# A change to a kernel

A Trainium2 kernel in Tile. Each change is traced through the code before it is run; then its result is given, and at the end why.

## The inputs

The reference program's inputs, by name, type and shape:

~~~text
L0_attn_x: float32 [16, 256, 128]
L0_attn_W_in: float32 [128, 256]
L0_attn_conv_x_w: float32 [4, 1, 128]
L0_attn_conv_x_b: float32 [128]
L0_attn_conv_z_w: float32 [4, 1, 128]
L0_attn_conv_z_b: float32 [128]
L0_attn_W_xdbl: float32 [128, 96]
L0_attn_W_dt: float32 [64, 128]
L0_attn_inv_dt: float32 [128]
L0_attn_D: float32 [128]
L0_attn_W_out: float32 [256, 128]
L0_attn_b_out: float32 [128]
L0_ffn_Wqkv: float32 [6, 128, 3072]
L0_ffn_q_scale: float32 [6, 64]
L0_ffn_k_scale: float32 [6, 64]
L0_ffn_Wo: float32 [6, 1024, 128]
L0_ffn_ln_g: float32 [6, 128]
L0_ffn_ln_b: float32 [6, 128]
L0_ffn_W1: float32 [6, 128, 682]
L0_ffn_b1: float32 [6, 682]
L0_ffn_W2: float32 [6, 341, 128]
L0_ffn_b2: float32 [6, 128]
~~~

## The kernel

This version passes the check below.

~~~python
from contextlib import ExitStack
import concourse.bass as bass
import concourse.tile as tile
from concourse import mybir
from concourse._compat import with_exitstack
from concourse.masks import make_identity
FP = mybir.dt.float32
BF = mybir.dt.bfloat16
I32 = mybir.dt.int32
AF = mybir.ActivationFunctionType
ALU = mybir.AluOpType
AX = mybir.AxisListType
B, L, DM = 16, 256, 128
NT = B * L
DEPTH = 6
H, DH, W = 16, 64, 32
NP = H // 2
DI = 341
CH = [(0, 128), (128, 128), (256, DI - 256)]
NS, DTR = 16, 64
G = 512
NG = NT // G
NB = L // 128
VW = DH + 1
@with_exitstack
def tile_kernel(ctx: ExitStack, tc: tile.TileContext, a, out):
    nc = tc.nc
    PSUM = bass.MemoryType.PSUM
    const = ctx.enter_context(tc.tile_pool(name="const", bufs=1))
    wts = ctx.enter_context(tc.tile_pool(name="wts", bufs=1))
    p = ctx.enter_context(tc.tile_pool(name="at", bufs=1))
    ff = ctx.enter_context(tc.tile_pool(name="ff", bufs=1))
    mb = ctx.enter_context(tc.tile_pool(name="mb", bufs=1))
    far = ctx.enter_context(tc.tile_pool(name="far", bufs=2, space=bass.MemoryType.DRAM))
    pst = ctx.enter_context(tc.tile_pool(name="pst", bufs=1, space=PSUM))
    psz = ctx.enter_context(tc.tile_pool(name="psz", bufs=2, space=PSUM))
    def pair(name, which):
        return pst.tile([128, 1024], FP, name=name, tag=which)
    def bank(name):
        return psz.tile([128, G], FP, name=name, tag="z")
    xT = const.tile([128, B, L + 1], FP, name="xT")
    nc.gpsimd.memset(xT[64:128, :, 0:1], 0.0)
    halves = ((slice(0, 64), 0), (slice(64, 128), 1))
    x_rows = a["x"].rearrange("(n p) d -> p n d", p=128)
    out_rows = out.rearrange("(n p) d -> p n d", p=128)
    ident = const.tile([128, 128], FP, name="ident")
    make_identity(nc, ident)
    mhalf = const.tile([128, 4], FP, name="mhalf")
    nc.gpsimd.memset(mhalf, -0.5)
    mask_f = p.tile([128, 3, 64], FP, name="mask_f")
    nc.gpsimd.dma_start(out=mask_f, in_=a["mask"])
    mask = const.tile([128, 3, 64], BF, name="mask")
    nc.vector.tensor_copy(mask, mask_f)
    ident_h = const.tile([128, 128], BF, name="ident_h")
    nc.vector.tensor_copy(ident_h, ident)
    rot = const.tile([128, NB, 4, DH], FP, name="rot")
    nc.gpsimd.dma_start(out=rot, in_=a["rot"])
    lnp = const.tile([128, 2, DEPTH], FP, name="lnp")
    nc.gpsimd.dma_start(out=lnp, in_=a["ln"])
    b1 = const.tile([128, DEPTH, 6], FP, name="b1")
    nc.gpsimd.dma_start(out=b1, in_=a["b1"])
    b2 = const.tile([128, DEPTH], FP, name="b2")
    nc.gpsimd.dma_start(out=b2, in_=a["b2"])
    w_in = const.tile([128, 2 * DM], FP, name="w_in")
    nc.gpsimd.dma_start(out=w_in, in_=a["W_in"])
    w_xd = const.tile([128, DTR + 2 * NS], FP, name="w_xd")
    nc.gpsimd.dma_start(out=w_xd, in_=a["W_xdbl"])
    w_dt = const.tile([DTR, DM], FP, name="w_dt")
    nc.gpsimd.dma_start(out=w_dt, in_=a["W_dt"])
    w_out = const.tile([128, 2, DM], FP, name="w_out")
    nc.gpsimd.dma_start(out=w_out, in_=a["W_out"].rearrange("(c p) m -> p c m", p=128))
    mp = const.tile([128, 13], FP, name="mp")
    nc.gpsimd.dma_start(out=mp, in_=a["mp"])
    wqkv_of, wo_of, ffw_of, tab_of = {}, {}, {}, {}
    def load_wqkv(layer, i):
        w = wts.tile([128, H * DH], FP, name=f"wqkv{i}")
        nc.sync.dma_start(out=w, in_=a["Wqkv"][layer, :, i * 1024 : (i + 1) * 1024])
        wqkv_of[layer, i] = w
    def load_wo(layer):
        wo = wts.tile([128, NP, DM], FP, name="wo", bufs=2)
        nc.sync.dma_start(out=wo, in_=a["Wo"][layer].rearrange("(c p) m -> p c m", p=128))
        wo_of[layer] = wo
    def load_ffn_weights(layer):
        w1 = wts.tile([128, 2 * DI], FP, name="w1")
        nc.sync.dma_start(out=w1, in_=a["W1"][layer])
        w2 = wts.tile([128, 3, DM], FP, name="w2")
        for c, (c0, n) in enumerate(CH):
            nc.sync.dma_start(out=w2[0:n, c, :], in_=a["W2"][layer, c0 : c0 + n, :])
        ffw_of[layer] = w1, w2
    def load_tab(layer):
        qks = wts.tile([128, 4 * DH], FP, name="qks", bufs=2)
        nc.gpsimd.dma_start(out=qks, in_=a["qks"][layer].partition_broadcast(128))
        tab = wts.tile([128, NB, 4 * DH], FP, name="tab", bufs=2)
        nc.vector.tensor_tensor(
            tab,
            rot.rearrange("p n f d -> p n (f d)"),
            qks.unsqueeze(1).to_broadcast([128, NB, 4 * DH]),
            ALU.mult,
        )
        tab_of[layer] = tab
    def bn_rows(pool, mv, xt, which):
        for i in which:
            st = pool.tile([128, 6], FP, name="st", bufs=2)
            nc.vector.bn_stats(st, xt[:, i, :])
            nc.vector.bn_aggr(mv[:, i, :], st)
    def row_rstd(pool, mv):
        rstd = pool.tile([128, 4], FP, name="rstd", bufs=2)
        nc.vector.tensor_scalar_add(rstd, mv[:, :, 1], 1e-5)
        nc.gpsimd.tensor_tensor(rstd, rstd, mhalf, ALU.pow)
        return rstd
    def row_stats(pool, xt):
        mv = pool.tile([128, 4, 2], FP, name="mv", bufs=2)
        bn_rows(pool, mv, xt, range(4))
        return mv, row_rstd(pool, mv)
    def normed(pool, to, xt, mv, rstd):
        shift = pool.tile([128, 4], FP, name="shift", bufs=2)
        nc.vector.scalar_tensor_tensor(shift, mv[:, :, 0], -1.0, rstd, ALU.mult, ALU.mult)
        for i in range(4):
            nc.scalar.activation(
                to[:, i, :], xt[:, i, :], AF.Identity,
                bias=shift[:, i : i + 1], scale=rstd[:, i : i + 1],
            )
    def turned(xt, name):
        pt = bank(name)
        for i in range(4):
            nc.tensor.transpose(pt[:, i * 128 : (i + 1) * 128], xt[:, i, :], ident)
        return pt
    def load_rows(pool, g, name, tag=None):
        xt = pool.tile([128, 4, DM], FP, name=name, tag=tag or name)
        nc.sync.dma_start(out=xt, in_=x_rows[:, 4 * g : 4 * g + 4, :])
        return xt
    def first_norm(g):
        xt = load_rows(ff, g, "xt")
        normed(ff, xt, xt, *row_stats(ff, xt))
        pt = turned(xt, "pt1")
        for hh, o in halves:
            nc.scalar.copy(
                xT[hh, 2 * g : 2 * g + 2, o : o + L], pt[hh].rearrange("p (s t) -> p s t", s=2)
            )
    s_of = {}
    def before_scan(g, to):
        xt = load_rows(mb, g, "xt_", "pad")
        yield
        mv = mb.tile([128, 4, 2], FP, name="mv", bufs=2)
        bn_rows(mb, mv, xt, range(2))
        yield
        bn_rows(mb, mv, xt, range(2, 4))
        stats = mv, row_rstd(mb, mv)
        yield
        normed(mb, xt, xt, *stats)
        yield
        pt = turned(xt, "pt1")
        xg = mb.tile([128, G], FP, name="xg", tag="q")
        nc.scalar.copy(xg, pt)
        yield
        cvs = []
        for half in range(2):
            pz = bank("pz")
            nc.tensor.matmul(
                pz, w_in[:, half * 128 : (half + 1) * 128], xg, start=True, stop=True
            )
            pad = mb.tile([128, 2, L + 3], FP, name="pad", tag="pad")
            nc.gpsimd.memset(pad[:, :, 0:1], 0.0)
            nc.gpsimd.memset(pad[:, :, L + 1 : L + 3], 0.0)
            nc.scalar.copy(pad[:, :, 1 : L + 1], pz.rearrange("p (s t) -> p s t", s=2))
            yield
            cv = mb.tile([128, 2, L], FP, name=f"cv{half}")
            k0 = 5 * half
            nc.vector.tensor_scalar(
                cv, pad[:, :, 0:L], mp[:, k0 : k0 + 1], mp[:, k0 + 4 : k0 + 5],
                ALU.mult, ALU.add,
            )
            for k in range(1, 4):
                nc.vector.scalar_tensor_tensor(
                    cv, pad[:, :, k : k + L], mp[:, k0 + k : k0 + k + 1], cv,
                    ALU.mult, ALU.add,
                )
                if k == 1:
                    yield
            cvs.append(cv.rearrange("p s t -> p (s t)"))
            yield
        for cv in cvs:
            nc.scalar.activation(cv, cv, AF.Silu)
        u, z = cvs
        to["z"] = far.tile([128, G], FP, name="z")
        nc.sync.dma_start(out=to["z"], in_=z)
        yield
        pl = bank("pl")
        nc.tensor.matmul(pl[0 : DTR + 2 * NS], w_xd, u, start=True, stop=True)
        low = mb.tile([DTR + 2 * NS, G], FP, name="low", tag="w")
        nc.scalar.copy(low, pl[0 : DTR + 2 * NS])
        rows = to["rows"] = far.tile([2, NS, G], FP, name="rows")
        nc.sync.dma_start(
            out=rows.rearrange("r n t -> (r n) t"), in_=low[DTR : DTR + 2 * NS]
        )
        yield
        pd = bank("pd")
        nc.tensor.matmul(pd, w_dt, low[0:DTR], start=True, stop=True)
        delta = v = mb.tile([128, G], FP, name="v", bufs=2)
        nc.vector.tensor_scalar(v, pd, mp[:, 10:11], mp[:, 10:11], ALU.add, ALU.add)
        e = mb.tile([128, G], FP, name="e")
        nc.scalar.activation(e, v, AF.Abs)
        nc.scalar.activation(e, e, AF.Exp, scale=-1.0)
        yield
        w = mb.tile([128, G], FP, name="w", tag="w")
        nc.vector.tensor_scalar_add(w, e, 2.0)
        nc.vector.reciprocal(w[:, 0:L], w[:, 0:L])
        yield
        nc.vector.reciprocal(w[:, L:G], w[:, L:G])
        nc.gpsimd.tensor_tensor(w, w, e, ALU.mult)
        w2_ = e
        nc.gpsimd.tensor_tensor(w2_, w, w, ALU.mult)
        yield
        q = mb.tile([128, G], FP, name="q", tag="q")
        nc.vector.tensor_scalar_mul(q, w2_, 1.0 / 17.0)
        for k in range(7, 0, -1):
            nc.vector.scalar_tensor_tensor(q, q, 1.0 / (2 * k + 1), w2_, ALU.add, ALU.mult)
            if k in (5, 3):
                yield
        yield
        nc.vector.scalar_tensor_tensor(q, q, 1.0, w, ALU.add, ALU.mult)
        nc.vector.tensor_scalar_max(v, v, 0.0)
        nc.vector.scalar_tensor_tensor(delta, q, 2.0, v, ALU.mult, ALU.add)
        yield
        du = mb.tile([128, G], FP, name="du", bufs=2)
        nc.vector.tensor_tensor(du, delta, u, ALU.mult)
        nc.gpsimd.memset(delta[:, L : L + 1], 1e30)
        y = mb.tile([128, G], FP, name="y", bufs=2)
        nc.vector.tensor_scalar_mul(y, u, mp[:, 11:12])
        to.update(delta=delta, du=du, y=y)
        yield
    def states(g, of):
        rows, delta, du, y = of["rows"], of["delta"], of["du"], of["y"]
        bc, dA, hs = {}, {}, {}
        for n in range(-2, NS + 1):
            if n + 2 < NS:
                bc[n + 2] = mb.tile([128, 2, G], FP, name="bc", bufs=3)
                nc.sync.dma_start(out=bc[n + 2], in_=rows[:, n + 2, :].partition_broadcast(128))
            if 0 <= n - 1:
                nc.gpsimd.tensor_tensor(hs[n - 1], bc[n - 1][:, 1, :], hs[n - 1], ALU.mult)
                nc.gpsimd.tensor_tensor(y, y, hs[n - 1], ALU.add)
            if 0 <= n < NS:
                hs[n] = mb.tile([128, G], FP, name="hs", bufs=2)
                nc.vector.tensor_tensor_scan(
                    hs[n], dA[n], bc[n][:, 0, :], 0.0, ALU.mult, ALU.add
                )
            if 0 <= n + 1 < NS:
                dA[n + 1] = mb.tile([128, G], FP, name="dA", bufs=2)
                nc.scalar.activation(dA[n + 1], delta, AF.Exp, scale=-float(n + 2))
                nc.gpsimd.tensor_tensor(
                    bc[n + 1][:, 0, :], bc[n + 1][:, 0, :], du, ALU.mult
                )
            if n == NS - 1:
                z = of["zt"] = mb.tile([128, G], FP, name="z", tag="pad")
                nc.sync.dma_start(out=z, in_=of["z"])
            yield
        po = bank("po")
        nc.tensor.matmul(po, w_out[:, 0, :], y, start=True, stop=False)
        nc.tensor.matmul(po, w_out[:, 1, :], of["zt"], start=False, stop=True)
        nc.scalar.activation(y, po, AF.Identity, bias=mp[:, 12:13])
        s_of[g] = far.tile([128, G], FP, name="s", bufs=NG)
        nc.sync.dma_start(out=s_of[g], in_=y)
        yield
    def feed_forward(layer, g):
        if g == 0:
            load_ffn_weights(layer)
        w1, w2 = ffw_of[layer]
        yield
        yield
        pt = bank("pt1")
        for i in range(4):
            c0 = (i % NB) * 128
            nc.tensor.transpose(
                pt[:, i * 128 : (i + 1) * 128], xT[:, 2 * g + i // NB, c0 : c0 + 128], ident
            )
        pt = pt.rearrange("p (n d) -> p n d", n=4)
        stats = row_stats(ff, pt)
        yield
        xt = ff.tile([128, 4, DM], FP, name="xt")
        normed(ff, xt, pt, *stats)
        yield
        yield
        pt = turned(xt, "pt1")
        xn = ff.tile([128, G], FP, name="xn")
        nc.scalar.activation(
            xn, pt, AF.Identity,
            bias=lnp[:, 1, layer : layer + 1], scale=lnp[:, 0, layer : layer + 1],
        )
        yield
        yield
        yield
        u = ff.tile([128, 3, G], FP, name="u")
        for c, (c0, n) in enumerate(CH):
            ph = pair("ph", "cab"[c])
            for i in range(2):
                nc.tensor.matmul(
                    ph[0:n, i * G : (i + 1) * G],
                    w1[:, i * DI + c0 : i * DI + c0 + n],
                    xn,
                    start=True,
                    stop=True,
                )
            gl = ff.tile([128, G], FP, name="gl", bufs=2)
            nc.scalar.activation(
                gl[0:n], ph[0:n, G : 2 * G], AF.Gelu, bias=b1[0:n, layer, 3 + c : 4 + c]
            )
            nc.vector.scalar_tensor_tensor(
                u[0:n, c, :],
                ph[0:n, 0:G],
                b1[0:n, layer, c : c + 1],
                gl[0:n],
                ALU.add,
                ALU.mult,
            )
        yield
        yield
        po = bank("po")
        for c, (c0, n) in enumerate(CH):
            nc.tensor.matmul(po, w2[0:n, c, :], u[0:n, c, :], start=(c == 0), stop=(c == 2))
        for hh, o in halves:
            res = xT[hh, 2 * g : 2 * g + 2, o : o + L]
            nc.vector.scalar_tensor_tensor(
                res,
                po[hh].rearrange("p (s t) -> p s t", s=2),
                b2[hh, layer : layer + 1],
                res,
                ALU.add,
                ALU.add,
            )
        if layer == DEPTH - 1:
            ending.append(g)
        yield
    def end(g):
        xr = load_rows(ff, g, "xr")
        sT = ff.tile([128, G], FP, name="sT")
        nc.sync.dma_start(out=sT, in_=s_of[g])
        sg = ff.tile([128, 2, L], FP, name="xn")
        for hh, o in halves:
            nc.scalar.activation(sg[hh], xT[hh, 2 * g : 2 * g + 2, o : o + L], AF.Silu)
        sg = sg.rearrange("p s t -> p (s t)")
        nc.vector.tensor_tensor(sg, sg, sT, ALU.mult)
        pt = bank("pt1")
        for i in range(4):
            cc = slice(i * 128, (i + 1) * 128)
            nc.tensor.transpose(pt[:, cc], sg[:, cc], ident)
        nc.vector.tensor_tensor(xr, pt.rearrange("p (n d) -> p n d", n=4), xr, ALU.add)
        nc.sync.dma_start(out=out_rows[:, 4 * g : 4 * g + 4, :], in_=xr)
    BL = B * NB
    blocks = [dict(layer=n // BL, s=n % BL // NB, blk=n % NB) for n in range(DEPTH * BL)]
    vts = [const.tile([128, 2, NP, VW], FP, name=f"vt{i}") for i in range(NB)]
    v2s = [const.tile([128, 4, NP * VW], FP, name=f"v2{i}") for i in range(NB)]
    kTs = [const.tile([128, NP, W + L], FP, name=f"kT{i}") for i in range(2)]
    for t in vts:
        nc.gpsimd.memset(t[:, :, :, DH : DH + 1], 1.0)
    for o in (0, 64):
        nc.gpsimd.memset(v2s[0][o : o + W, 0, :], 0.0)
    for t in kTs:
        nc.gpsimd.memset(t[:, :, 0:W], 0.0)
    def product(n, i, pq):
        b = blocks[n]
        layer, s, blk = b["layer"], b["s"], b["blk"]
        if n % BL == 0:
            load_wqkv(layer, i)
        wq = wqkv_of[layer, i]
        xb = xT[:, s, blk * 128 : (blk + 1) * 128]
        for c in range(2):
            cc = slice(c * 512, (c + 1) * 512)
            nc.tensor.matmul(pq[:, cc], xb, wq[:, cc], start=True, stop=True)
        return pq
    def project(n, i):
        pq = blocks[n]["pq"] = product(n, i, pair("pq", "b"))
        sq = p.tile([128, 1024], FP, name="sq", bufs=2)
        nc.scalar.activation(sq, pq, AF.Square)
        blocks[n]["sq"] = sq
    def rotate(n, i):
        b = blocks[n]
        blk, pq = b["blk"], b["pq"]
        tab = tab_of[b["layer"]]
        cos = tab[:, blk, 2 * i * DH : (2 * i + 1) * DH]
        sin = tab[:, blk, (2 * i + 1) * DH : (2 * i + 2) * DH]
        t1 = p.tile([128, 1024], FP, name="t1", bufs=4)
        nc.vector.tensor_tensor(
            t1.rearrange("p (h d) -> p h d", h=H),
            pq.rearrange("p (h d) -> p h d", h=H),
            cos.unsqueeze(1).to_broadcast([128, H, DH]),
            ALU.mult,
        )
        t2 = p.tile([128, 1024], FP, name="t2")
        nc.vector.tensor_tensor(
            t2.rearrange("p (h f d) -> p h f d", h=H, f=2),
            pq.rearrange("p (h f d) -> p h f d", h=H, f=2)[:, :, ::-1, :],
            sin.rearrange("p (f d) -> p f d", f=2)
            .unsqueeze(1)
            .to_broadcast([128, H, 2, DH // 2]),
            ALU.mult,
        )
        nc.gpsimd.tensor_tensor(t1, t1, t2, ALU.add)
        b.setdefault("qk", []).append(t1)
    def values(n):
        b = blocks[n]
        blk = b["blk"]
        pq = product(n, 2, pair("pq", "c"))
        vt = vts[blk]
        nc.scalar.copy(
            vt[:, :, :, 0:DH].rearrange("p r c d -> p c r d"),
            pq.rearrange("p (c r d) -> p c r d", c=NP, r=2),
        )
        vt = vt.rearrange("p r c d -> p r (c d)")
        v2 = v2s[blk]
        for r in range(2):
            o = r * 64
            if blk:
                before = vts[blk - 1].rearrange("p r c d -> p r (c d)")
                nc.sync.dma_start(out=v2[o : o + W, 0, :], in_=before[96:128, r, :])
            nc.sync.dma_start(out=v2[o + W : o + 64, 0, :], in_=vt[0:W, r, :])
            for j in range(1, 4):
                nc.sync.dma_start(
                    out=v2[o : o + 64, j, :], in_=vt[W * (j - 1) : W * (j + 1), r, :]
                )
    def lengths(n, i):
        b = blocks[n]
        if i == 0:
            b["ss"] = p.tile([128, 2 * H], FP, name="ss", bufs=2)
        nc.vector.tensor_reduce(
            b["ss"][:, i * H : (i + 1) * H],
            b["sq"].rearrange("p (h d) -> p h d", h=H),
            AX.X,
            ALU.add,
        )
    def scale(n):
        b = blocks[n]
        ss = b["ss"]
        nc.vector.tensor_scalar_max(ss, ss, 1e-24)
        y = p.tile([128, 2 * H], FP, name="y", bufs=2)
        yi = y.bitcast(I32)
        nc.vector.tensor_scalar(yi, ss.bitcast(I32), 1, None, ALU.logical_shift_right)
        nc.vector.tensor_scalar(yi, yi, -1.0, float(0x5F3759DF), ALU.mult, ALU.add)
        nc.gpsimd.tensor_scalar(ss, ss, -0.5, None, ALU.mult)
        t = p.tile([128, 2 * H], FP, name="t", bufs=2)
        for _ in range(3):
            nc.gpsimd.tensor_tensor(t, y, y, ALU.mult)
            nc.gpsimd.tensor_tensor(t, t, ss, ALU.mult)
            nc.gpsimd.tensor_scalar(t, t, 1.5, None, ALU.add)
            nc.gpsimd.tensor_tensor(y, y, t, ALU.mult)
        for i in range(2):
            t3 = b["qk"][i].rearrange("p (h d) -> p h d", h=H)
            nc.gpsimd.tensor_tensor(
                t3,
                t3,
                y[:, i * H : (i + 1) * H].unsqueeze(2).to_broadcast([128, H, DH]),
                ALU.mult,
            )
    def transposed(to, of, pt):
        for c in range(NP):
            cc = slice(c * 128, (c + 1) * 128)
            nc.tensor.transpose(pt[:, cc], of[:, cc], ident)
        nc.scalar.copy(to, pt.rearrange("p (c t) -> p c t", c=NP))
    def turn(n):
        b = blocks[n]
        blk = b["blk"]
        kT = b["kT"] = kTs[b["s"] % 2]
        qT = b["qT"] = p.tile([128, NP, 128], FP, name="qT")
        transposed(qT, b["qk"][0], pair("pt", "c"))
        transposed(kT[:, :, W + blk * 128 : W + (blk + 1) * 128], b["qk"][1], pair("pt", "a"))
    def score(n):
        b = blocks[n]
        blk, qT, kT = b["blk"], b["qT"], b["kT"]
        pscore = pair("pscore", "c")
        sc4 = pscore.rearrange("p (r c k) -> p r c k", r=2, c=NP)
        for j in range(4):
            for r in range(2):
                jj, ii = slice(j * W, (j + 1) * W), slice((j + r) % 4 * W, ((j + r) % 4 + 1) * W)
                nc.tensor.matmul(
                    sc4[jj, r],
                    ident_h[ii, ii],
                    mask[ii, r if blk == 0 else 2, :].unsqueeze(1).to_broadcast([W, NP, 64]),
                    start=True,
                    stop=False,
                    skip_group_check=True,
                )
        for c in range(NP):
            for j in range(4):
                jj = slice(j * W, (j + 1) * W)
                k0 = blk * 128 + j * W
                for r in range(2):
                    rr = slice(r * 64, (r + 1) * 64)
                    nc.tensor.matmul(
                        sc4[jj, r, c, :],
                        qT[rr, c, jj],
                        kT[rr, c, k0 : k0 + 64],
                        start=False,
                        stop=True,
                        skip_group_check=True,
                    )
        top = p.tile([128, 2, NP], FP, name="top", bufs=2)
        nc.vector.tensor_reduce(
            top.rearrange("p r c -> p (r c)"),
            pscore.rearrange("p (h k) -> p h k", h=H),
            AX.X,
            ALU.max,
        )
        at = b["at"] = p.tile([128, 1024], FP, name="at")
        nc.vector.tensor_tensor(
            at.rearrange("p (c r k) -> p r c k", c=NP, r=2),
            sc4,
            top.unsqueeze(3).to_broadcast([128, 2, NP, 64]),
            ALU.subtract,
        )
    def soften(n):
        at = blocks[n]["at"]
        nc.scalar.activation(at, at, AF.Exp)
    def turn_weights(n):
        b = blocks[n]
        b["aT"] = p.tile([128, NP, 128], FP, name="aT")
        transposed(b["aT"], b["at"], pair("pt", "a"))
    def attend(n):
        b = blocks[n]
        aT, v2 = b["aT"], v2s[b["blk"]]
        b["pav"] = pair("pav", "a").rearrange("p (r x) -> p r x", r=2)[:, :, 0 : 7 * VW]
        b["pav"] = b["pav"].rearrange("p r (c d) -> p r c d", c=7)
        b["pav7"] = [bank("pav7") for r in range(2)]
        for c in (7, 0, 1, 2, 3, 4, 5, 6):
            for j in range(4):
                jj = slice(j * W, (j + 1) * W)
                for r in range(2):
                    rr = slice(r * 64, (r + 1) * 64)
                    nc.tensor.matmul(
                        b["pav7"][r][jj, 0:VW] if c == 7 else b["pav"][jj, r, c, :],
                        aT[rr, c, jj],
                        v2[rr, j, c * VW : (c + 1) * VW],
                        start=True,
                        stop=True,
                    )
    def divide(n):
        b = blocks[n]
        o = b["o"] = p.tile([128, 1024], FP, name="o")
        o4 = o.rearrange("p (c r d) -> p r c d", c=NP, r=2)
        den = p.tile([128, 2, NP], FP, name="den", bufs=2)
        for r in range(2):
            last = b["pav7"][r]
            nc.vector.reciprocal(den[:, r, 7:8], last[:, DH : DH + 1])
            nc.scalar.activation(o4[:, r, 7, :], last[:, 0:DH], AF.Copy, scale=den[:, r, 7:8])
        nc.vector.reciprocal(den[:, :, 0:7].unsqueeze(3), b["pav"][:, :, :, DH : DH + 1])
        nc.vector.tensor_tensor(
            o4[:, :, 0:7, :],
            b["pav"][:, :, :, 0:DH],
            den[:, :, 0:7].unsqueeze(3).to_broadcast([128, 2, 7, DH]),
            ALU.mult,
        )
    def turn_out(n):
        b = blocks[n]
        b["oT"] = p.tile([128, NP, 128], FP, name="oT")
        transposed(b["oT"], b["o"], pair("pt", "a"))
    def close(n):
        b = blocks[n]
        wo = wo_of[b["layer"]]
        pw = bank("pw")
        for c in range(NP):
            nc.tensor.matmul(
                pw[:, 0:128],
                wo[:, c, :],
                b["oT"][:, c, :],
                start=(c == 0),
                stop=(c == NP - 1),
            )
        t0 = b["blk"] * 128
        for hh, o in halves:
            res = xT[hh, b["s"], t0 + o : t0 + o + 128]
            nc.vector.tensor_tensor(res, pw[hh, 0:128], res, ALU.add)
        blocks[n] = None
    feeds, ending = [], []
    def branch():
        to = {}
        for _ in before_scan(0, to):
            yield
        for g in range(NG):
            of, to = to, {}
            two = [states(g, of), before_scan(g + 1, to) if g + 1 < NG else iter(())]
            for _ in range(21):
                for one in two:
                    next(one, None)
                    yield
    scan = branch()
    def feed():
        if feeds:
            try:
                next(feeds[0])
            except StopIteration:
                feeds.pop(0)
    last = DEPTH * BL - 1
    with tc.manual_schedule():
        load_tab(0)
        load_wo(0)
        for g in range(2):
            first_norm(g)
        for n in range(-3, last + 1):
            if 0 <= n + 3 <= 5:
                first_norm(n + 5)
            def do(step, ahead, *args):
                if 0 <= n + ahead <= last:
                    step(n + ahead, *args)
            if n % BL == BL // 2 and n // BL + 1 < DEPTH:
                load_tab(n // BL + 1)
                load_wo(n // BL + 1)
            feed()
            do(lengths, 2, 1)
            do(scale, 2)
            do(turn_weights, 0)
            do(score, 1)
            do(project, 3, 0)
            do(soften, 1)
            do(rotate, 3, 0)
            do(attend, 0)
            do(divide, 0)
            do(lengths, 3, 0)
            do(values, 1)
            next(scan, None)
            feed()
            do(project, 3, 1)
            do(rotate, 3, 1)
            do(turn_out, 0)
            do(turn, 2)
            feed()
            next(scan, None)
            do(close, 0)
            if ending:
                end(ending.pop(0))
            if n >= 0 and n % 4 == 3:
                feeds.append(feed_forward(n // BL, n % BL // 4))
        for _ in scan:
            pass
        while feeds:
            feed()
        for g in ending:
            end(g)
def _constants():
    import numpy as np
    f = np.float32
    row, key = np.arange(128)[:, None] % W, np.arange(64)[None, :]
    seen = (key >= row) & (key <= row + W)
    first = seen & ((np.arange(128)[:, None] >= W) | (key >= W))
    mask = np.stack([first, np.roll(first, W, 0), seen], 1)
    mask = np.where(mask, f(0), f(-1e30)).astype(f)
    half = np.arange(0, DH, 2, dtype=f)
    inv_freq = f(1) / f(10000) ** (half / f(DH))
    t = np.arange(L, dtype=f)
    freqs = t[:, None] * inv_freq[None, :]
    freqs = np.concatenate([freqs, freqs], -1)
    base = (half + f(0.4 * DH)) / f(1.4 * DH)
    power = (t - f(L // 2)) / f(W // 2)
    scale = base[None, :] ** power[:, None]
    scale = np.concatenate([scale, scale], -1)
    cos, sin = np.cos(freqs), np.sin(freqs)
    sin = np.concatenate([-sin[:, : DH // 2], sin[:, DH // 2 :]], -1)
    inv = f(1) / scale
    inv = f(8) * inv
    rot = np.stack([cos * scale, sin * scale, cos * inv, sin * inv], 1).astype(f)
    rot = rot.reshape(NB, 128, 4, DH).transpose(1, 0, 2, 3)
    return np.ascontiguousarray(mask), np.ascontiguousarray(rot)
def _laid_out(i):
    import numpy as np
    def n(name):
        return np.asarray(i[name])
    mask, rot = _constants()
    qs, ks = n("L0_ffn_q_scale"), n("L0_ffn_k_scale")
    def halves_swapped(s):
        return np.concatenate([s[:, DH // 2 :], s[:, : DH // 2]], -1)
    b1 = np.zeros((128, DEPTH, 6), np.float32)
    for part in range(2):
        for c, (c0, m) in enumerate(CH):
            at = part * DI + c0
            b1[:m, :, 3 * part + c] = n("L0_ffn_b1")[:, at : at + m].T
    mp = [n("L0_attn_conv_x_w")[:, 0, :].T, n("L0_attn_conv_x_b")[:, None]]
    mp += [n("L0_attn_conv_z_w")[:, 0, :].T, n("L0_attn_conv_z_b")[:, None]]
    mp += [n(f"L0_attn_{k}")[:, None] for k in ("inv_dt", "D", "b_out")]
    arrays = {
        "x": n("L0_attn_x").reshape(NT, DM),
        "W_in": n("L0_attn_W_in"),
        "W_xdbl": n("L0_attn_W_xdbl"),
        "W_dt": n("L0_attn_W_dt"),
        "W_out": n("L0_attn_W_out"),
        "mp": np.concatenate(mp, 1),
        "Wqkv": n("L0_ffn_Wqkv"),
        "Wo": n("L0_ffn_Wo"),
        "W1": n("L0_ffn_W1"),
        "W2": n("L0_ffn_W2"),
        "qks": np.concatenate([qs, halves_swapped(qs), ks, halves_swapped(ks)], 1),
        "ln": np.stack([n("L0_ffn_ln_g").T, n("L0_ffn_ln_b").T], 1),
        "b1": b1,
        "b2": n("L0_ffn_b2").T,
        "mask": mask,
        "rot": rot,
    }
    return {k: np.ascontiguousarray(v) for k, v in arrays.items()}
def kernel(**inputs):
    import concourse.bacc as bacc
    from concourse.bass_utils import run_bass_kernel_spmd as run
    nc = bacc.Bacc("TRN2", target_bir_lowering=False, num_devices=1)
    arrays = _laid_out(inputs)
    aps = {
        k: nc.dram_tensor(f"in_{k}", v.shape, mybir.dt.from_np(v.dtype), kind="ExternalInput").ap()
        for k, v in arrays.items()
    }
    out = nc.dram_tensor("out", (NT, DM), FP, kind="ExternalOutput").ap()
    with tile.TileContext(nc) as tc:
        tile_kernel(tc, aps, out)
    r = run(nc, [{f"in_{k}": v for k, v in arrays.items()}], core_ids=[0])
    return r.results[0]["out"].reshape(B, L, DM)
~~~

## The check

Each version is built for the chip and then run in the instruction-level simulator with its race detector on. The run must end, and the outputs must be finite and agree with the reference within bounds. A version can fail by a data race, a semaphore race, a deadlock, NaN or inf, wrong values, a read of memory that it has not written, or a refusal by the build. The simulator fills memory that was never written with NaN and refuses most reads of bytes that still belong to an earlier tile. Tile gives a tile its slot at its first write; tiles of one tag take their slots in the order in which the code first writes them, while other ready work may be reordered; a deadlock over slots is found when the kernel is built.

## Change 1, to the kernel above

~~~diff
--- before.py
+++ after.py
@@ -47,35 +47,58 @@
     make_identity(nc, ident)
     mhalf = const.tile([128, 4], FP, name="mhalf")
     nc.gpsimd.memset(mhalf, -0.5)
-    mask_f = p.tile([128, 3, 64], FP, name="mask_f")
-    nc.gpsimd.dma_start(out=mask_f, in_=a["mask"])
-    mask = const.tile([128, 3, 64], BF, name="mask")
-    nc.vector.tensor_copy(mask, mask_f)
-    ident_h = const.tile([128, 128], BF, name="ident_h")
-    nc.vector.tensor_copy(ident_h, ident)
-    rot = const.tile([128, NB, 4, DH], FP, name="rot")
-    nc.gpsimd.dma_start(out=rot, in_=a["rot"])
-    lnp = const.tile([128, 2, DEPTH], FP, name="lnp")
-    nc.gpsimd.dma_start(out=lnp, in_=a["ln"])
-    b1 = const.tile([128, DEPTH, 6], FP, name="b1")
-    nc.gpsimd.dma_start(out=b1, in_=a["b1"])
-    b2 = const.tile([128, DEPTH], FP, name="b2")
-    nc.gpsimd.dma_start(out=b2, in_=a["b2"])
-    w_in = const.tile([128, 2 * DM], FP, name="w_in")
-    nc.gpsimd.dma_start(out=w_in, in_=a["W_in"])
-    w_xd = const.tile([128, DTR + 2 * NS], FP, name="w_xd")
-    nc.gpsimd.dma_start(out=w_xd, in_=a["W_xdbl"])
-    w_dt = const.tile([DTR, DM], FP, name="w_dt")
-    nc.gpsimd.dma_start(out=w_dt, in_=a["W_dt"])
-    w_out = const.tile([128, 2, DM], FP, name="w_out")
-    nc.gpsimd.dma_start(out=w_out, in_=a["W_out"].rearrange("(c p) m -> p c m", p=128))
-    mp = const.tile([128, 13], FP, name="mp")
-    nc.gpsimd.dma_start(out=mp, in_=a["mp"])
-    wqkv_of, wo_of, ffw_of, tab_of = {}, {}, {}, {}
+    def load_rows(pool, g, name, tag=None):
+        xt = pool.tile([128, 4, DM], FP, name=name, tag=tag or name)
+        nc.sync.dma_start(out=xt, in_=x_rows[:, 4 * g : 4 * g + 4, :])
+        return xt
+    wqkv_of, wo_of, ffw_of, qks_of, tab_of = {}, {}, {}, {}, {}
     def load_wqkv(layer, i):
-        w = wts.tile([128, H * DH], FP, name=f"wqkv{i}")
+        w = wts.tile([128, H * DH], FP, name="wqkv", bufs=4)
         nc.sync.dma_start(out=w, in_=a["Wqkv"][layer, :, i * 1024 : (i + 1) * 1024])
         wqkv_of[layer, i] = w
+    def load_qks(layer):
+        qks = wts.tile([128, 4 * DH], FP, name="qks")
+        nc.sync.dma_start(out=qks, in_=a["qks"][layer].partition_broadcast(128))
+        qks_of[layer] = qks
+    first_rows = [load_rows(ff, 0, "xt")]
+    load_wqkv(0, 0)
+    first_rows.append(load_rows(ff, 1, "xn"))
+    load_wqkv(0, 1)
+    load_qks(0)
+    rot = const.tile([128, NB, 4, DH], FP, name="rot")
+    nc.scalar.dma_start(out=rot, in_=a["rot"])
+    mask_f = ff.tile([128, 3, 64], FP, name="mask_f", tag="gl", bufs=2)
+    nc.scalar.dma_start(out=mask_f, in_=a["mask"])
+    mp = const.tile([128, 5], FP, name="mp")
+    w_in = ff.tile([128, 2 * DM], FP, name="w_in", tag="gl", bufs=2)
+    taps = p.tile([128, 4, 2 * DM], FP, name="taps", tag="o")
+    w_xd = const.tile([128, DTR + 2 * NS], FP, name="w_xd")
+    w_dt = const.tile([DTR, DM], FP, name="w_dt")
+    w_out = const.tile([128, 2, DM], FP, name="w_out")
+    lnp = const.tile([128, 2, DEPTH], FP, name="lnp")
+    b1 = const.tile([128, DEPTH, 6], FP, name="b1")
+    b2 = const.tile([128, DEPTH], FP, name="b2")
+    for to, what in (
+        (taps, a["taps"].partition_broadcast(128)),
+        (w_in, a["W_in"]),
+        (mp, a["mp"]),
+        (w_xd, a["W_xdbl"]),
+        (w_dt, a["W_dt"]),
+        (w_out, a["W_out"].rearrange("(c p) m -> p c m", p=128)),
+        (lnp, a["ln"]),
+        (b1, a["b1"]),
+        (b2, a["b2"]),
+    ):
+        nc.scalar.dma_start(out=to, in_=what)
+    mask = const.tile([128, 3, 64], BF, name="mask")
+    ident_h = const.tile([128, 128], BF, name="ident_h")
+    w_conv = const.tile([128, 4, 2 * DM], FP, name="w_conv")
+    def make_constants():
+        nc.vector.tensor_copy(ident_h, ident)
+        nc.vector.tensor_copy(mask, mask_f)
+        nc.vector.tensor_tensor(
+            w_conv, taps, w_in.unsqueeze(1).to_broadcast([128, 4, 2 * DM]), ALU.mult
+        )
     def load_wo(layer):
         wo = wts.tile([128, NP, DM], FP, name="wo", bufs=2)
         nc.sync.dma_start(out=wo, in_=a["Wo"][layer].rearrange("(c p) m -> p c m", p=128))
@@ -87,14 +110,12 @@
         for c, (c0, n) in enumerate(CH):
             nc.sync.dma_start(out=w2[0:n, c, :], in_=a["W2"][layer, c0 : c0 + n, :])
         ffw_of[layer] = w1, w2
-    def load_tab(layer):
-        qks = wts.tile([128, 4 * DH], FP, name="qks", bufs=2)
-        nc.gpsimd.dma_start(out=qks, in_=a["qks"][layer].partition_broadcast(128))
+    def make_tab(layer):
         tab = wts.tile([128, NB, 4 * DH], FP, name="tab", bufs=2)
         nc.vector.tensor_tensor(
             tab,
             rot.rearrange("p n f d -> p n (f d)"),
-            qks.unsqueeze(1).to_broadcast([128, NB, 4 * DH]),
+            qks_of[layer].unsqueeze(1).to_broadcast([128, NB, 4 * DH]),
             ALU.mult,
         )
         tab_of[layer] = tab
@@ -105,79 +126,63 @@
             nc.vector.bn_aggr(mv[:, i, :], st)
     def row_rstd(pool, mv):
         rstd = pool.tile([128, 4], FP, name="rstd", bufs=2)
-        nc.vector.tensor_scalar_add(rstd, mv[:, :, 1], 1e-5)
+        nc.gpsimd.tensor_scalar(rstd, mv[:, :, 1], 1e-5, None, ALU.add)
         nc.gpsimd.tensor_tensor(rstd, rstd, mhalf, ALU.pow)
         return rstd
     def row_stats(pool, xt):
         mv = pool.tile([128, 4, 2], FP, name="mv", bufs=2)
         bn_rows(pool, mv, xt, range(4))
         return mv, row_rstd(pool, mv)
-    def normed(pool, to, xt, mv, rstd):
-        shift = pool.tile([128, 4], FP, name="shift", bufs=2)
-        nc.vector.scalar_tensor_tensor(shift, mv[:, :, 0], -1.0, rstd, ALU.mult, ALU.mult)
+    def normed(to, xt, mv, rstd):
         for i in range(4):
-            nc.scalar.activation(
-                to[:, i, :], xt[:, i, :], AF.Identity,
-                bias=shift[:, i : i + 1], scale=rstd[:, i : i + 1],
+            nc.vector.tensor_scalar(
+                to[:, i, :], xt[:, i, :], mv[:, i, 0:1], rstd[:, i : i + 1],
+                ALU.subtract, ALU.mult,
             )
     def turned(xt, name):
         pt = bank(name)
         for i in range(4):
             nc.tensor.transpose(pt[:, i * 128 : (i + 1) * 128], xt[:, i, :], ident)
         return pt
-    def load_rows(pool, g, name, tag=None):
-        xt = pool.tile([128, 4, DM], FP, name=name, tag=tag or name)
-        nc.sync.dma_start(out=xt, in_=x_rows[:, 4 * g : 4 * g + 4, :])
-        return xt
+    xn_of = {}
     def first_norm(g):
-        xt = load_rows(ff, g, "xt")
-        normed(ff, xt, xt, *row_stats(ff, xt))
+        if len(first_rows) <= g:
+            first_rows.append(load_rows(ff, g, ("xt", "xn")[g % 2]))
+        xt = first_rows[g]
+        yield
+        stats = row_stats(ff, xt)
+        yield
+        normed(xt, xt, *stats)
         pt = turned(xt, "pt1")
+        xn_of[g] = far.tile([128, G], FP, name="xn", bufs=NG)
         for hh, o in halves:
-            nc.scalar.copy(
-                xT[hh, 2 * g : 2 * g + 2, o : o + L], pt[hh].rearrange("p (s t) -> p s t", s=2)
-            )
+            at = xT[hh, 2 * g : 2 * g + 2, o : o + L]
+            nc.scalar.copy(at, pt[hh].rearrange("p (s t) -> p s t", s=2))
+            nc.sync.dma_start(out=xn_of[g][hh].rearrange("p (s t) -> p s t", s=2), in_=at)
+        yield
     s_of = {}
     def before_scan(g, to):
-        xt = load_rows(mb, g, "xt_", "pad")
-        yield
-        mv = mb.tile([128, 4, 2], FP, name="mv", bufs=2)
-        bn_rows(mb, mv, xt, range(2))
-        yield
-        bn_rows(mb, mv, xt, range(2, 4))
-        stats = mv, row_rstd(mb, mv)
-        yield
-        normed(mb, xt, xt, *stats)
-        yield
-        pt = turned(xt, "pt1")
-        xg = mb.tile([128, G], FP, name="xg", tag="q")
-        nc.scalar.copy(xg, pt)
+        pad = mb.tile([128, 2, L + 3], FP, name="pad", tag="pad")
+        nc.gpsimd.memset(pad[:, :, 0:1], 0.0)
+        nc.gpsimd.memset(pad[:, :, L + 1 : L + 3], 0.0)
+        nc.sync.dma_start(
+            out=pad[:, :, 1 : L + 1], in_=xn_of[g].rearrange("p (s t) -> p s t", s=2)
+        )
         yield
         cvs = []
         for half in range(2):
             pz = bank("pz")
-            nc.tensor.matmul(
-                pz, w_in[:, half * 128 : (half + 1) * 128], xg, start=True, stop=True
-            )
-            pad = mb.tile([128, 2, L + 3], FP, name="pad", tag="pad")
-            nc.gpsimd.memset(pad[:, :, 0:1], 0.0)
-            nc.gpsimd.memset(pad[:, :, L + 1 : L + 3], 0.0)
-            nc.scalar.copy(pad[:, :, 1 : L + 1], pz.rearrange("p (s t) -> p s t", s=2))
-            yield
-            cv = mb.tile([128, 2, L], FP, name=f"cv{half}")
-            k0 = 5 * half
-            nc.vector.tensor_scalar(
-                cv, pad[:, :, 0:L], mp[:, k0 : k0 + 1], mp[:, k0 + 4 : k0 + 5],
-                ALU.mult, ALU.add,
-            )
-            for k in range(1, 4):
-                nc.vector.scalar_tensor_tensor(
-                    cv, pad[:, :, k : k + L], mp[:, k0 + k : k0 + k + 1], cv,
-                    ALU.mult, ALU.add,
+            for k in range(4):
+                nc.tensor.matmul(
+                    pz.rearrange("p (s t) -> p s t", s=2),
+                    w_conv[:, k, half * 128 : (half + 1) * 128],
+                    pad[:, :, k : k + L],
+                    start=(k == 0),
+                    stop=(k == 3),
                 )
-                if k == 1:
-                    yield
-            cvs.append(cv.rearrange("p s t -> p (s t)"))
+            cv = mb.tile([128, G], FP, name=f"cv{half}")
+            nc.scalar.activation(cv, pz, AF.Identity, bias=mp[:, half : half + 1])
+            cvs.append(cv)
             yield
         for cv in cvs:
             nc.scalar.activation(cv, cv, AF.Silu)
@@ -197,8 +202,8 @@
         pd = bank("pd")
         nc.tensor.matmul(pd, w_dt, low[0:DTR], start=True, stop=True)
         delta = v = mb.tile([128, G], FP, name="v", bufs=2)
-        nc.vector.tensor_scalar(v, pd, mp[:, 10:11], mp[:, 10:11], ALU.add, ALU.add)
-        e = mb.tile([128, G], FP, name="e")
+        nc.vector.tensor_scalar(v, pd, mp[:, 2:3], mp[:, 2:3], ALU.add, ALU.add)
+        e = mb.tile([128, G], FP, name="e", tag="cv1")
         nc.scalar.activation(e, v, AF.Abs)
         nc.scalar.activation(e, e, AF.Exp, scale=-1.0)
         yield
@@ -226,7 +231,7 @@
         nc.vector.tensor_tensor(du, delta, u, ALU.mult)
         nc.gpsimd.memset(delta[:, L : L + 1], 1e30)
         y = mb.tile([128, G], FP, name="y", bufs=2)
-        nc.vector.tensor_scalar_mul(y, u, mp[:, 11:12])
+        nc.vector.tensor_scalar_mul(y, u, mp[:, 3:4])
         to.update(delta=delta, du=du, y=y)
         yield
     def states(g, of):
@@ -257,7 +262,7 @@
         po = bank("po")
         nc.tensor.matmul(po, w_out[:, 0, :], y, start=True, stop=False)
         nc.tensor.matmul(po, w_out[:, 1, :], of["zt"], start=False, stop=True)
-        nc.scalar.activation(y, po, AF.Identity, bias=mp[:, 12:13])
+        nc.scalar.activation(y, po, AF.Identity, bias=mp[:, 4:5])
         s_of[g] = far.tile([128, G], FP, name="s", bufs=NG)
         nc.sync.dma_start(out=s_of[g], in_=y)
         yield
@@ -277,7 +282,7 @@
         stats = row_stats(ff, pt)
         yield
         xt = ff.tile([128, 4, DM], FP, name="xt")
-        normed(ff, xt, pt, *stats)
+        normed(xt, pt, *stats)
         yield
         yield
         pt = turned(xt, "pt1")
@@ -331,8 +336,8 @@
             ending.append(g)
         yield
     def end(g):
-        xr = load_rows(ff, g, "xr")
-        sT = ff.tile([128, G], FP, name="sT")
+        xr = load_rows(ff, g, "xr", "xt")
+        sT = ff.tile([128, G], FP, name="sT", tag="gl", bufs=2)
         nc.sync.dma_start(out=sT, in_=s_of[g])
         sg = ff.tile([128, 2, L], FP, name="xn")
         for hh, o in halves:
@@ -359,16 +364,16 @@
     def product(n, i, pq):
         b = blocks[n]
         layer, s, blk = b["layer"], b["s"], b["blk"]
-        if n % BL == 0:
-            load_wqkv(layer, i)
         wq = wqkv_of[layer, i]
         xb = xT[:, s, blk * 128 : (blk + 1) * 128]
         for c in range(2):
             cc = slice(c * 512, (c + 1) * 512)
             nc.tensor.matmul(pq[:, cc], xb, wq[:, cc], start=True, stop=True)
+        if n % BL == BL - 1 and i < 2 and layer + 1 < DEPTH:
+            load_wqkv(layer + 1, i + 1)
         return pq
     def project(n, i):
-        pq = blocks[n]["pq"] = product(n, i, pair("pq", "b"))
+        pq = blocks[n]["pq"] = product(n, i, pair("pq", "b" if i == 0 or n >= 3 else "a"))
         sq = p.tile([128, 1024], FP, name="sq", bufs=2)
         nc.scalar.activation(sq, pq, AF.Square)
         blocks[n]["sq"] = sq
@@ -378,7 +383,7 @@
         tab = tab_of[b["layer"]]
         cos = tab[:, blk, 2 * i * DH : (2 * i + 1) * DH]
         sin = tab[:, blk, (2 * i + 1) * DH : (2 * i + 2) * DH]
-        t1 = p.tile([128, 1024], FP, name="t1", bufs=4)
+        t1 = p.tile([128, 1024], FP, name="t1", bufs=6)
         nc.vector.tensor_tensor(
             t1.rearrange("p (h d) -> p h d", h=H),
             pq.rearrange("p (h d) -> p h d", h=H),
@@ -420,34 +425,37 @@
     def lengths(n, i):
         b = blocks[n]
         if i == 0:
-            b["ss"] = p.tile([128, 2 * H], FP, name="ss", bufs=2)
+            b["ss"] = blocks[n - 1]["ss"] if n % 2 else p.tile([128, 4 * H], FP, name="ss", bufs=2)
+        j = 2 * (n % 2) + i
         nc.vector.tensor_reduce(
-            b["ss"][:, i * H : (i + 1) * H],
+            b["ss"][:, j * H : (j + 1) * H],
             b["sq"].rearrange("p (h d) -> p h d", h=H),
             AX.X,
             ALU.add,
         )
-    def scale(n):
-        b = blocks[n]
-        ss = b["ss"]
+    def invert(n):
+        ss = blocks[n]["ss"]
         nc.vector.tensor_scalar_max(ss, ss, 1e-24)
-        y = p.tile([128, 2 * H], FP, name="y", bufs=2)
+        y = p.tile([128, 4 * H], FP, name="y", bufs=2)
         yi = y.bitcast(I32)
         nc.vector.tensor_scalar(yi, ss.bitcast(I32), 1, None, ALU.logical_shift_right)
         nc.vector.tensor_scalar(yi, yi, -1.0, float(0x5F3759DF), ALU.mult, ALU.add)
-        nc.gpsimd.tensor_scalar(ss, ss, -0.5, None, ALU.mult)
-        t = p.tile([128, 2 * H], FP, name="t", bufs=2)
+        t = p.tile([128, 4 * H], FP, name="t", bufs=2)
         for _ in range(3):
             nc.gpsimd.tensor_tensor(t, y, y, ALU.mult)
             nc.gpsimd.tensor_tensor(t, t, ss, ALU.mult)
-            nc.gpsimd.tensor_scalar(t, t, 1.5, None, ALU.add)
+            nc.gpsimd.tensor_scalar(t, t, -0.5, 1.5, ALU.mult, ALU.add)
             nc.gpsimd.tensor_tensor(y, y, t, ALU.mult)
+        blocks[n - 1]["inv"] = blocks[n]["inv"] = y
+    def scale(n):
+        b = blocks[n]
         for i in range(2):
+            j = 2 * (n % 2) + i
             t3 = b["qk"][i].rearrange("p (h d) -> p h d", h=H)
             nc.gpsimd.tensor_tensor(
                 t3,
                 t3,
-                y[:, i * H : (i + 1) * H].unsqueeze(2).to_broadcast([128, H, DH]),
+                b["inv"][:, j * H : (j + 1) * H].unsqueeze(2).to_broadcast([128, H, DH]),
                 ALU.mult,
             )
     def transposed(to, of, pt):
@@ -549,25 +557,28 @@
         )
     def turn_out(n):
         b = blocks[n]
-        b["oT"] = p.tile([128, NP, 128], FP, name="oT")
-        transposed(b["oT"], b["o"], pair("pt", "a"))
+        if b["blk"] == 0:
+            b["oT"] = p.tile([128, NP, L], FP, name="oT")
+        else:
+            b["oT"] = blocks[n - 1]["oT"]
+        t0 = b["blk"] * 128
+        transposed(b["oT"][:, :, t0 : t0 + 128], b["o"], pair("pt", "a"))
     def close(n):
         b = blocks[n]
         wo = wo_of[b["layer"]]
         pw = bank("pw")
         for c in range(NP):
             nc.tensor.matmul(
-                pw[:, 0:128],
+                pw[:, 0:L],
                 wo[:, c, :],
                 b["oT"][:, c, :],
                 start=(c == 0),
                 stop=(c == NP - 1),
             )
-        t0 = b["blk"] * 128
         for hh, o in halves:
-            res = xT[hh, b["s"], t0 + o : t0 + o + 128]
-            nc.vector.tensor_tensor(res, pw[hh, 0:128], res, ALU.add)
-        blocks[n] = None
+            res = xT[hh, b["s"], o : o + L]
+            nc.vector.tensor_tensor(res, pw[hh, 0:L], res, ALU.add)
+        blocks[n - 1] = blocks[n] = None
     feeds, ending = [], []
     def branch():
         to = {}
@@ -576,7 +587,7 @@
         for g in range(NG):
             of, to = to, {}
             two = [states(g, of), before_scan(g + 1, to) if g + 1 < NG else iter(())]
-            for _ in range(21):
+            for _ in range(NS + 4):
                 for one in two:
                     next(one, None)
                     yield
@@ -589,40 +600,54 @@
                 feeds.pop(0)
     last = DEPTH * BL - 1
     with tc.manual_schedule():
-        load_tab(0)
+        norms = [first_norm(0), first_norm(1)]
+        for _ in range(3):
+            next(norms[0])
+        make_constants()
+        make_tab(0)
+        load_wqkv(0, 2)
         load_wo(0)
-        for g in range(2):
-            first_norm(g)
-        for n in range(-3, last + 1):
-            if 0 <= n + 3 <= 5:
-                first_norm(n + 5)
+        for n in range(-4, last + 1):
+            for g in range(2, NG):
+                if n == 3 * g - 8:
+                    norms.append(first_norm(g))
             def do(step, ahead, *args):
                 if 0 <= n + ahead <= last:
                     step(n + ahead, *args)
-            if n % BL == BL // 2 and n // BL + 1 < DEPTH:
-                load_tab(n // BL + 1)
-                load_wo(n // BL + 1)
+            layer = n // BL + 1
+            if 0 < layer < DEPTH:
+                if n % BL == BL // 2:
+                    load_wqkv(layer, 0)
+                    load_wo(layer)
+                    load_qks(layer)
+                elif n % BL == BL // 2 + 4:
+                    make_tab(layer)
             feed()
-            do(lengths, 2, 1)
+            do(lengths, 3, 1)
+            if n % 2 == 0:
+                do(invert, 3)
             do(scale, 2)
             do(turn_weights, 0)
             do(score, 1)
-            do(project, 3, 0)
+            do(project, 4, 0)
             do(soften, 1)
-            do(rotate, 3, 0)
+            do(rotate, 4, 0)
+            for one in norms[1:]:
+                next(one, None)
             do(attend, 0)
             do(divide, 0)
-            do(lengths, 3, 0)
+            do(lengths, 4, 0)
             do(values, 1)
             next(scan, None)
             feed()
-            do(project, 3, 1)
-            do(rotate, 3, 1)
+            do(project, 4, 1)
+            do(rotate, 4, 1)
             do(turn_out, 0)
             do(turn, 2)
             feed()
             next(scan, None)
-            do(close, 0)
+            if n % 2:
+                do(close, 0)
             if ending:
                 end(ending.pop(0))
             if n >= 0 and n % 4 == 3:
@@ -670,15 +695,15 @@
         for c, (c0, m) in enumerate(CH):
             at = part * DI + c0
             b1[:m, :, 3 * part + c] = n("L0_ffn_b1")[:, at : at + m].T
-    mp = [n("L0_attn_conv_x_w")[:, 0, :].T, n("L0_attn_conv_x_b")[:, None]]
-    mp += [n("L0_attn_conv_z_w")[:, 0, :].T, n("L0_attn_conv_z_b")[:, None]]
-    mp += [n(f"L0_attn_{k}")[:, None] for k in ("inv_dt", "D", "b_out")]
+    taps = np.concatenate([n(f"L0_attn_conv_{k}_w")[:, 0, :] for k in "xz"], 1)
+    mp = [n(f"L0_attn_{k}")[:, None] for k in ("conv_x_b", "conv_z_b", "inv_dt", "D", "b_out")]
     arrays = {
         "x": n("L0_attn_x").reshape(NT, DM),
         "W_in": n("L0_attn_W_in"),
         "W_xdbl": n("L0_attn_W_xdbl"),
         "W_dt": n("L0_attn_W_dt"),
         "W_out": n("L0_attn_W_out"),
+        "taps": taps,
         "mp": np.concatenate(mp, 1),
         "Wqkv": n("L0_ffn_Wqkv"),
         "Wo": n("L0_ffn_Wo"),
@@ -695,7 +720,7 @@
 def kernel(**inputs):
     import concourse.bacc as bacc
     from concourse.bass_utils import run_bass_kernel_spmd as run
-    nc = bacc.Bacc("TRN2", target_bir_lowering=False, num_devices=1)
+    nc = bacc.Bacc("TRN2", target_bir_lowering=False, num_devices=1, dynamic_dma_scratch_size=1024)
     arrays = _laid_out(inputs)
     aps = {
         k: nc.dram_tensor(f"in_{k}", v.shape, mybir.dt.from_np(v.dtype), kind="ExternalInput").ap()
~~~

### Trace

1. Hunks in order.
 - Setup: constants load through `nc.scalar.dma_start`. `w_in` and `mask_f` use ff tag `gl` (2 slots) and `taps` uses at tag `o`. New `w_conv` is [128,4,256].
 - Weights: `wqkv` becomes one tag with 4 slots, `qks` has one slot, and `make_tab` is separate.
 - Norm: `row_rstd` adds on GpSimd and `normed` is a Vector subtract/mult. `first_norm` is a generator on tags `xt`/`xn` that also stores to DRAM `xn_of[g]`.
 - `before_scan`: reads `xn_of` into `pad`, does the convolution as 4 matmuls, and puts `e` in tag `cv1`. `mp` columns are renumbered.
 - `end`: uses tags `xt`, `gl`, `xn`.
 - Attention: early `project` uses pair "a", `t1` has 6 slots, `ss`/`y`/`t` are 64 wide, `invert` is new, `oT` is [128,8,256], and `close` runs on odd n.
 - Driver: starts at -4, projects 4 ahead, runs 20 scan rounds. Host adds `taps`. DMA scratch is 1024.

2. Convolution algebra. `conv_x_w[:, 0, :]` is [4,128], since its transpose filled four columns of `mp` before. The x/z concat gives [4,256]. `w_conv[p,k,m] = taps[k,m] * W_in[p,m]`, so the sum over k of `w_conv[:,k,·]` with `pad[:, :, k:k+L]` equals projecting and then convolving. `W_in` has no bias, so zero padding (one left, two right) commutes. The group has `start=(k == 0)` and 512 fp32 columns, one bank. `mp` order is x_b, z_b, inv_dt, D, b_out, which matches columns 0, 1, 2:3, 3:4, 4:5.

3. Who writes what is read? `pad` columns 0 and 257:259 come from memsets, 1:257 from the DMA. `xn_of[g]` gets both partition halves from xT before any residual add, and Tile orders the two. `before_scan(0)` starts at n=-4, after three `next(norms[0])`. `make_constants` runs before `w_conv`, `mask` and `ident_h` are read. No new name lacks a writer.

4. Operand legality. `normed` passes two fp32 [128,1] scalars, and its PSUM `pt` is the only tensor input. The GpSimd ops touch only SBUF. No DMA is left on GpSimd, so the 1024-byte scratch holds no software descriptors; the Trainium skill places those rings in the GpSimd path only (DMA page).

5. Space in bytes per partition.
 - const: xT 16448, vts 8320, v2s 16640, kTs 18432, w_conv 4096, rest about 5440; about 69376.
 - wts: 16384+1024+8192+2752+1536+4096 = 33984.
 - at: t1 24576, sq 8192, oT 8192, five tiles of 4096 (o, t2, qT, at, aT), small ones 1792; 63232.
 - ff: 2048+2048+4096+6144+192 = 14528.
 - mb: bc 12288, v/du/y/hs/dA 4096 each, pad 2080, cv0/cv1/w/q 2048 each; 43040.
 - Total 224160. 224 KiB is 229376, less 1024 gives 228352. It fits by about 4,000, provided the scratch argument has its printed effect.

6. Norm inverse. At even n, `lengths(n+3,1)` completes an `ss` holding blocks n+2 and n+3, and `invert(n+3)` follows. At n=-2 that is blocks 0 and 1, then `scale(0)`; at n=-1 `scale(1)` reads `y` columns 32:64. The last is invert(191) at n=188. `t*ss*(-0.5)+1.5` equals the old form. `sq` for i=0 is reduced before `project(n+4,1)` replaces the key.

7. Depths. At the end of iteration n, `t1` holds blocks n+2, n+3, n+4: six. Weights: (0,0),(0,1),(0,2) fill three slots, and (1,0) at n=16 takes the fourth. (1,1) is loaded after product(31,0), the last reader of (0,0), and (1,2) after product(31,1). (2,0) at n=48 takes the slot of (0,2), last read at n=30. `qks` is loaded at n=16 and used at 20, and the table is needed at 28.

8. `oT`: block 0 writes 0:128, block 1 writes 128:256, and `close` reads all on odd n before the next `oT`. Blocks n-1 and n are cleared together; `lengths` for an odd block needs only its predecessor far ahead. `feed_forward(g)` transposes xT at n=4g+4, after close(4g+3).

9. Norm timing. `first_norm(g)` loads at 3g-8 and ends at 3g-6; `project(4g)` runs at 4g-4. For g=1 that is -2 against 0, g=2: 0 against 4, g=7: 15 against 24. No read of xT comes early.

10. Slot question on `xt`/`xn` (one slot each). Feed-forward 0 takes its fourth `next` at the top of n=5 and first writes `xt`. `first_norm(4)` loaded `xt` at n=4, takes stats at n=5 and normalises at n=6. So the Vector write at n=5 waits for readers written later, on Vector itself. Likewise g=7 holds `xn` over 13..15 while feed-forward writes `xn` at the end of 13. If `manual_schedule` froze each engine's order, both would deadlock.

11. Is there a cycle without a frozen order? The norm's load, stats and `normed` need nothing of the feed-forward. Its `pt1` needs tag `z`, where the feed-forward's `pt` holds one slot. Before it in tag order come two `pav7`, scan banks, the feed-forward's second `pt1` and `pw`. `pav7[0]` can be written by its own matmuls, read by `divide` and released before `pav7[1]` starts, so one slot serves them in turn. `mv` and `rstd` have two slots. For g=7 the held `ph` pairs come after all that the norm's `pt1` needs. Since other ready work may be reordered, the two `pav7` alone close no cycle.

12. The unchanged `states` already leans on this: `bc[n + 2]` is first written one line before the read of `bc[n - 1]`, with three slots. That inversion crosses engines, whereas step 10's is within Vector, so it supports the closing only in part. What `manual_schedule` does is not printed.

13. Remaining reuse. `e` on `cv1` begins after z is stored to DRAM. `z` on `pad` is written at state step 18, after the convolution read `pad`. `end` runs at n≡3 mod 4, when `xt`, `xn` and `gl` are idle. Twenty rounds cover 20 state steps and 13 preparation steps. Early pair "a" is released before `turn`.

14. Weighing. Values, shapes, space and first writers hold. The riskiest new access is the feed-forward's `xt = ff.tile(...)` against `first_norm(4)`; it can close only if the waiting write can be passed by the norm's ready work. A pass is the likelier forecast, with a slot deadlock as the serious alternative.

Verdict before the run: it passes the check (chance of passing: 62 in 100).

### Result

The version deadlocked.

~~~text
DeadlockException: Deadlock detected!
Tile xt_1863 (needed by I-1864, InstTensorScalarPtr from kernel.py::138) is waiting for a slot of tag 'xt' (without tag= or offset=, a tile's tag is its name) of pool 'ff' (bufs=1); all of that tag's slots are held by xt_1693.
Tile pav7_1988 (needed by I-1990, InstMatmult from kernel.py::535) is waiting for a slot of tag 'z' of pool 'psz' (bufs=2); all of that tag's slots are held by pav7_1987, pt1_1835.
If the tiles on a line above must be live at the same time, raise bufs= for their tag or give some of them another tag.
  line 730, in kernel: with tile.TileContext(nc) as tc:
~~~

## Trying a fix

Step 10 found this fault: feed-forward 0's `xt_1863`, needed by Vector's I-1864, waits for `xt_1693`, the load of `first_norm(4)`. `pt1_1835` therefore stays in `z`, and `pav7_1988` waits. The start rule `n == 3 * g - 8` must keep both windows apart, also for g=7's `xn`.

~~~diff
--- before.py
+++ after.py
@@ -610,5 +610,5 @@
         for n in range(-4, last + 1):
             for g in range(2, NG):
-                if n == 3 * g - 8:
+                if n == 4 * g - 10 + g % 2:
                     norms.append(first_norm(g))
             def do(step, ahead, *args):
~~~

Norms 2 to 7 start at -2, 3, 6, 11, 14 and 19, ending two iterations later. Even ones miss feed-forward's `xt` at n≡1 mod 4; odd ones end before its `xn` write late in such an iteration. Each ends before `project(4g)` at 4g-4, and long before `before_scan(g)`. Space and slot counts stay the same, and `mv` has the two slots it needs. The remaining risk is a hidden second fault in the large change, such as space or values. Chance of passing: 86 in 100.

The patched version passed the check.

The run bears out that moving the norms' starts removes the deadlock; the patched version was not run on a chip. The patch cures the fault. It keeps every shared slot and the three-step norm. It gives up lead: norms 3 to 7 start later than with `3 * g - 8`, g=7 ending at n=21 instead of 15. The same line also parts g=7 from the feed-forward on `xn`, an overlap that no run tested alone.

## Why change 1 failed

A tile waits for its tag's slot until the holder's last reader has run, and tiles of one tag are first written in code order; the check states the latter. The last readers of `xt_1693` are the transposes in the norm's third step, one iteration later. Their bank `pt1` has tag `z` and is first written after `pav7_1988`. That tile finds both banks held, by `pt1_1835` and `pav7_1987`, and `pt1_1835` is held until the feed-forward has written `xt_1863` from it. That the matmuls of `attend` kept their code order under `manual_schedule`, so that `pav7_1987` could not be released first, is inferred from the deadlock. Before the change, `first_norm` ran whole in one call, so no feed-forward step could fall between its load and its last read.

On a chip. The build stops while the instructions are being ordered, so no program exists and nothing reaches a chip.

The trace in hindsight. Step 10 found the collision, but followed it only to the readers on Vector; the last readers are the transposes on TensorE, which need a `z` bank. Step 11 then dismissed it by assuming that later ready work passes the blocked instruction, and that "`pav7[0]` can be written by its own matmuls, read by `divide` and released before `pav7[1]` starts".

The code of `attend` writes `for j in range(4)` outside `for r in range(2)`. The second matmul already needs `pav7[1]`, before the other three row groups of `pav7[0]` are written. The instruction that the message names for the second `pav7` tile fits that second matmul. In code order two free `z` banks are needed at once, and one was held by the feed-forward's `pt1`.

Step 12 noted that `manual_schedule` was unsettled and that its precedent crossed engines, yet step 14 rested the pass on it. Step 11's clearing of g=7 on `xn` (n=13 to 15) leaned on the same assumption. That second overlap was not run alone, and the patched version lacks it, since g=7 then runs from n=19 to 21.

Step 7 also misplaced the peak of `t1`, without harm: six tiles are live just before `do(turn, 2)`, and by the end of iteration n only the four of blocks n+3 and n+4 are still needed.

To carry over. When generators that interleave under `manual_schedule` come to share a one-slot tag, list for each the step that first writes the tile and the step that last reads it, and treat an overlap as a likely deadlock if the releasing work comes later in code order on the blocked engine, or waits on any engine, through another shared tag for instance, for something that needs the blocked write. Check also whether a loop such as `for j` outside `for r` needs two slots of a shared PSUM tag at once.
